# A change to a kernel

A Trainium2 kernel in raw Bass. Each change is traced through the code before it is run; then its result is given, and at the end why.

## The inputs

From the reference program:

~~~python
kernel_name = 'mk_macaron_d1_jaxref_r4_72dc9d'
~~~

The reference program's inputs, by name, type and shape:

~~~text
L0_attn_x: float32 [1, 4096, 256]
L0_attn_W_q: float32 [256, 1024]
L0_attn_W_k: float32 [256, 1024]
L0_attn_W_v: float32 [256, 1024]
L0_attn_W_gate: float32 [256, 1024]
L0_attn_b_gate: float32 [1024]
L0_attn_W_o: float32 [1024, 256]
L0_ffn_router_w: float32 [256, 8]
L0_ffn_router_b: float32 [8]
L0_ffn_w_c_fc: float32 [8, 256, 1024]
L0_ffn_b_c_fc: float32 [8, 1, 1024]
L0_ffn_w_gate: float32 [8, 256, 1024]
L0_ffn_b_gate: float32 [8, 1, 1024]
L0_ffn_w_c_proj: float32 [8, 1024, 256]
L0_ffn_b_c_proj: float32 [8, 1, 256]
~~~

## The kernel

This version passes the check below. Parts that the changes do not touch are left out, as marked.

~~~python
from contextlib import ExitStack
import concourse.bass as bass
from concourse import mybir
ALU = mybir.AluOpType
ACT = mybir.ActivationFunctionType
AX_X = mybir.AxisListType.X
F32 = mybir.dt.float32
F32R = mybir.dt.float32r
BF16 = mybir.dt.bfloat16
U32 = mybir.dt.uint32
P = 128
T = 4096
C = 256
KC = C // P
TILES = T // P
EPS = 1e-5
E = 8
TOPK = 2
HID = 1024
HJ = HID // P
CAP = int(1.2 * TOPK * T // E)
ROWS = E * CAP
PICKS = TOPK * TILES
SKIP = 1 << 17
BIG = 1e30
GROUPS = [(s, min(512, CAP - s)) for s in range(0, CAP, 512)]
GROUP_TILES = [[(o, min(P, n - o)) for o in range(0, n, P)] for _, n in GROUPS]
Y_TILES = sum(len(t) for t in GROUP_TILES)
NG = len(GROUPS)
UNITS = NG * HJ
HEADS = 16
DH = 64
NPAIR = HEADS * DH // P
SUPER = 4
NSUP = TILES // SUPER
QUARTERS = 4
QT = TILES // QUARTERS
SW = SUPER * P
HALF = P // 2
LIMIT = 80.0
BLOCKS = [(0, q * QT, QT) for q in range(QUARTERS)] + [(1, 0, TILES)]
CLEAR_ROWS = 8
CLEAR = CLEAR_ROWS * P
CLEARS = -(-ROWS // CLEAR)
CONSTS = 5
ATT_CLEARS = 8
RING = 16
assert ROWS % CLEAR_ROWS == 0 and NG == 3 and Y_TILES % 2 == 0
class Steps:
    def __init__(self, eng, sem):
        self.eng, self.sem, self.base, self.n = eng, sem, 0, 0
    def after(self, ins):
        ins.then_inc(self.sem, 1)
        self.n += 1
        self.eng.wait_ge(self.sem, self.base + self.n)
    def loop(self, lo, hi, per, body):
        start = self.base + self.n
        with self.eng.Fori(lo, hi) as i:
            self.base, self.n = start + (i - lo) * per, 0
            body(i)
            assert self.n == per, (self.n, per)
        self.base, self.n = start + (hi - lo) * per, 0
def macaron(nc, x_in, w_q, w_k, w_v, w_gate, b_gate, w_o, router_w, router_b,
            w_fc, b_fc, w_g, b_g, w_proj, b_proj, out):
    with ExitStack() as ctx:
        def sb(name, shape, dt=F32):
            return ctx.enter_context(nc.sbuf_tensor(name, shape, dt))
        def sem(name):
            return ctx.enter_context(nc.semaphore(name))
        expert_in = nc.dram_tensor("expert_in", (ROWS, C), F32, kind="Internal").ap()
        expert_out = nc.dram_tensor("expert_out", (ROWS, C), F32, kind="Internal").ap()
        x = sb("x", [P, TILES, C])
        wide = sb("wide", [P, 8192])
        temp = sb("temp", [P, 2048])
        rows = sb("rows", [P, 1024])
        halves = sb("halves", [P, 32768], F32R)
        ident = sb("ident", [P, P])
        causal = sb("causal", [P, P], BF16)
        before = sb("before", [P, P], BF16)
        limit = sb("limit", [P, HALF], BF16)
        rank = sb("rank", [P, E])
        router = sb("router", [P, KC, E])
        router_bias = sb("router_bias", [P, E])
        rstd = sb("rstd", [P, TILES])
        read_slot = sb("read_slot", [P, PICKS], U32)
        weight1 = sb("weight1", [P, TILES])
        weight2 = sb("weight2", [P, TILES])
        bias_fc = sb("bias_fc", [P, E * HJ])
        bias_g = sb("bias_g", [P, E * HJ])
# ... lines 90 to 92 left out
        carry = sb("carry", [P, 2, SUPER + 2])
        spare = sb("spare", [P, P])
        long = sb("long", [1, E], U32)
        def part(t, at, *dims):
            n = 1
            for d in dims:
                n *= d
            v = t[:, at:at + n]
            names = "abc"[:len(dims)]
            if len(dims) == 1:
                return v
            return v.rearrange(f"p ({' '.join(names)}) -> p {' '.join(names)}",
                               **{names[i]: dims[i] for i in range(1, len(dims))})
        xn = part(wide, 0, TILES, C)
        raw_fc = part(wide, 0, KC, HID)
        raw_g = part(wide, 2048, KC, HID)
        raw_proj = part(wide, 4096, HJ, C)
        xg = [part(wide, 6144, 4, C), part(wide, 7168, 4, C)]
        got = part(wide, 0, RING, TOPK, C)
        g_sb = [part(temp, 0, 512), part(temp, 512, 512)]
        hg = [part(temp, 1024, 512), part(temp, 1536, 512)]
        y_sb = part(rows, 0, 2, C)
        y_bias = part(rows, 512, C)
        fc_hi, fc_lo, gw_hi, gw_lo = (part(halves, 2048 * i, KC, HID) for i in range(4))
        pr_hi, pr_lo = (part(halves, 2048 * i, HJ, C) for i in (4, 5))
        s_hi = [part(halves, 12288 + 8192 * i, HJ, 512) for i in range(2)]
        s_lo = [part(halves, 16384 + 8192 * i, HJ, 512) for i in range(2)]
        xt_hi = [part(halves, 28672 + 2048 * i, KC, 512) for i in range(2)]
        xt_lo = [part(halves, 29696 + 2048 * i, KC, 512) for i in range(2)]
        xnt = [part(rows, 0, KC, SW), part(temp, 0, KC, SW)]
        taken = part(temp, 1024, 256)
        hot = part(temp, 1280, 256).bitcast(BF16)
        resume = part(temp, 1536, 128).bitcast(BF16)
        logits = part(temp, 1664, QT, E)
        chosen = part(temp, 1728, QT, E)
        pos = part(temp, 1792, PICKS)
        best = part(temp, 1856, PICKS)
        write_slot = part(temp, 1920, PICKS).bitcast(U32)
        top = [part(temp, 1984, QT), part(temp, 1992, QT)]
        given = [part(temp, 2000, E), part(temp, 2008, E)]
        first_slot = part(temp, 2016, TILES)
        ones = part(spare, 0, P // 2).bitcast(BF16)
        over = part(spare, P // 2, TILES)
        v_sb = part(wide, 0, SUPER, HEADS * DH)
        near = part(wide, 4096, SUPER, 2 * (HALF + 1)).rearrange("p a (h n) -> p a h n", h=2)
        far = part(wide, 4616, SUPER, 2 * (HALF + 1)).rearrange("p a (h n) -> p a h n", h=2)
        qd = [part(wide, 5136, SUPER, P), part(wide, 5648, SUPER, P)]
        kd = part(wide, 6160, SUPER, P)
        prob = [part(wide, 6672, SUPER, P), part(wide, 7184, SUPER, P)]
        stats_now = part(wide, 7696, SUPER, 6)
        mean_now, var_now, rstd_now, step_now = (part(wide, 7720 + SUPER * i, SUPER) for i in range(4))
        kdt = part(temp, 0, SUPER, P)
        state_in = part(temp, 512, SUPER, P)
        state = part(temp, 1024, NPAIR, DH)
        factors = part(temp, 1536, DH * (SUPER + 2))
        states = part(wide, 7736, DH * (SUPER + 2))
        xna = part(rows, 0, SUPER, C)
        raw_w = [part(wide, 2048 * i, 2048) for i in range(4)] + [part(temp, 0, 2048)]
        wq, wk, wz, wv = ([part(halves, 4096 * i, KC, 1024), part(halves, 4096 * i + 2048, KC, 1024)]
                          for i in range(4))
        wo = [part(halves, 16384, NPAIR, C), part(halves, 18432, NPAIR, C)]
        xa = [part(halves, 20480, KC, SW), part(halves, 21504, KC, SW)]
        ot = [part(halves, 22528, NPAIR, SW), part(halves, 26624, NPAIR, SW)]
        got4 = part(halves, 30720, SUPER, TOPK, C).bitcast(F32)
        bank = [ctx.enter_context(nc.psum_tensor(f"bank{i}", [P, 512], F32)) for i in range(8)]
        x_loaded = [sem(f"x_loaded{i}") for i in range(4)]
# ... lines 159 to 177 left out
        slots_made = sem("slots_made")
        scattered = [sem(f"scattered{i}") for i in range(4)]
        fc_staged = sem("fc_staged")
        proj_staged = sem("proj_staged")
        fc_hi_made, fc_split = sem("fc_hi_made"), sem("fc_split")
        proj_hi_made, proj_split = sem("proj_hi_made"), sem("proj_split")
        bias_loaded = sem("bias_loaded")
        xg_loaded = [sem("xg_loaded0"), sem("xg_loaded1")]
        xg_turned = sem("xg_turned")
        xt_hi_made, xt_split = sem("xt_hi_made"), sem("xt_split")
        up_done = sem("up_done")
        g_copied = sem("g_copied")
        hg_made = sem("hg_made")
        silu_made = sem("silu_made")
        s_hi_made, s_split = sem("s_hi_made"), sem("s_split")
        y_done = sem("y_done")
        y_copied = sem("y_copied")
        y_stored = [sem("y_stored0"), sem("y_stored1")]
        rows_got = [sem(f"rows_got{i}") for i in range(RING)]
        row1_added, combined = sem("row1_added"), sem("combined")
        aw_staged = [sem(f"aw_staged{i}") for i in range(5)]
        aw_hi_made, aw_split = sem("aw_hi_made"), sem("aw_split")
        stats4_made, var4_made = sem("stats4_made"), sem("var4_made")
        log_var4_made, rstd4_made = sem("log_var4_made"), sem("rstd4_made")
        att_cleared = sem("att_cleared")
        xna_made, xna_turned = sem("xna_made"), sem("xna_turned")
        xa_hi_made, xa_split = sem("xa_hi_made"), sem("xa_split")
        z_done, q_done, k_done = sem("z_done"), sem("q_done"), sem("k_done")
        z_used, log_made, log_summed = sem("z_used"), sem("log_made"), sem("log_summed")
        near_made, far_made, qk_made = sem("near_made"), sem("far_made"), sem("qk_made")
        v_done, v_copied = sem("v_done"), sem("v_copied")
        k_turned, kdt_copied = sem("k_turned"), sem("kdt_copied")
        scores_done, prob_made = sem("scores_done"), sem("prob_made")
        kv_done, state_ready, state_kept = sem("kv_done"), sem("state_ready"), sem("state_kept")
        o_done, ot_hi_made, ot_split = sem("o_done"), sem("ot_hi_made"), sem("ot_split")
        wo_done, wo_added = sem("wo_done"), sem("wo_added")
        stored = sem("stored")
        block = ctx.enter_context(nc.Block())
        def wait_past(eng, sem_, value):
            if not (isinstance(value, int) and value == 0):
                eng.wait_ge(sem_, value)
        def as_f32(ap):
            return ap.bitcast(F32)
        def has_last_group(eng, e):
            return eng.value_load(long[0:1, bass.ds(e, 1)], min_val=0, max_val=1)
        def passes(hi_lo_a, hi_lo_b):
            (ah, al), (bh, bl) = hi_lo_a, hi_lo_b
            return [(ah, bh), (ah, bl), (al, bh)]
        tok = "(i p) c -> p i c"
        @block.sync
        def _(sp):
# ... lines 229 to 240 left out
            for at in range(0, ROWS, CLEAR):
                n = min(CLEAR, ROWS - at) // CLEAR_ROWS
                sp.dma_start(expert_in[at:at + n * CLEAR_ROWS, :].rearrange("(p a) c -> p (a c)", a=CLEAR_ROWS),
                             as_f32(halves[0:n, 0:CLEAR_ROWS * C])).then_inc(cleared, 16)
            def load_rows(r, e, n):
                u = r * E + e
                wait_past(sp, xg_turned, [u * NG, u * NG, u * NG + 1][n])
                buf = n % 2
                s, m = GROUPS[n]
                full = m // P
                at = e * CAP + s
                sp.dma_start(xg[buf][:, 0:full, :],
                             expert_in[bass.ds(at, full * P), :].rearrange(tok, p=P)).then_inc(xg_loaded[buf], 16)
                if m % P:
                    sp.dma_start(xg[buf][0:m % P, full, :],
                                 expert_in[bass.ds(at + full * P, m % P), :]).then_inc(xg_loaded[buf], 16)
            def stage_fc(r, e):
                wait_past(sp, fc_split, (r * E + e) * 8)
                sp.dma_start(raw_fc, w_fc[e].rearrange("(a p) n -> p a n", p=P)).then_inc(fc_staged, 16)
                sp.dma_start(raw_g, w_g[e].rearrange("(a p) n -> p a n", p=P)).then_inc(fc_staged, 16)
            def stage_proj(r, e):
                wait_past(sp, proj_split, (r * E + e) * 4)
                sp.dma_start(raw_proj, w_proj[e].rearrange("(a p) n -> p a n", p=P)).then_inc(proj_staged, 16)
            def load_bias(r, e):
                sp.dma_start(y_bias, b_proj[e].to_broadcast([P, C])).then_inc(bias_loaded, 16)
            def store_y(r, e, t):
                u = r * E + e
                sp.wait_ge(y_copied, u * Y_TILES + t + 1)
                n = t // 4 if t < 8 else 2
                o, m = GROUP_TILES[n][t - 4 * n]
                at = e * CAP + GROUPS[n][0] + o
                sp.dma_start(expert_out[bass.ds(at, m), :], y_sb[0:m, t % 2, :]).then_inc(y_stored[t % 2], 16)
            def stage_attention(n, *producer):
                w = (w_q, w_k, w_gate, w_v, w_o)[n]
                sp.wait_ge(*producer)
                sp.dma_start(raw_w[n].rearrange("p (a n) -> p a n", a=w.shape[0] // P),
                             w.rearrange("(a p) n -> p a n", p=P)).then_inc(aw_staged[n], 16)
# ... lines 278 to 298 left out
            for r in range(2):
# ... lines 300 to 308 left out
                load_bias(r, 0)
                with sp.Fori(0, E - 1) as e:
                    expert(r, e, False)
                expert(r, E - 1, True)
            with sp.Fori(0, TILES) as i:
                sp.wait_ge(combined, TILES + i + 1)
                sp.dma_start(out[0, bass.ds(i * P, P), :], x[:, bass.ds(i, 1), :].rearrange("p a c -> p (a c)")).then_inc(stored, 16)
            sp.wait_ge(stored, TILES * 16)
        @block.gpsimd
        def _(pool):
            steps = Steps(pool, pool_steps)
            steps.after(nc.gpsimd.memset(ident[:], 0.0))
            steps.after(nc.gpsimd.memset(causal[:], 1.0))
            steps.after(nc.gpsimd.memset(before[:], 1.0))
            nc.gpsimd.affine_select(out=ident[:], in_=ident[:], compare_op=ALU.not_equal, fill=1.0, base=0,
                                    pattern=[[-1, P]], channel_multiplier=1).then_inc(consts_made, 1)
            nc.gpsimd.affine_select(out=causal[:], in_=causal[:], compare_op=ALU.is_ge, fill=0.0, base=0,
                                    pattern=[[1, P]], channel_multiplier=-1).then_inc(consts_made, 1)
            nc.gpsimd.affine_select(out=before[:], in_=before[:], compare_op=ALU.is_gt, fill=0.0, base=0,
                                    pattern=[[1, P]], channel_multiplier=-1).then_inc(consts_made, 1)
            nc.gpsimd.memset(limit[:], LIMIT).then_inc(consts_made, 1)
            nc.gpsimd.iota(rank[:], [[-1, E]], base=E, channel_multiplier=0,
                           allow_small_or_imprecise_dtypes=True).then_inc(consts_made, 1)
            for r in range(2):
                for n, (k, first, tiles) in enumerate(BLOCKS):
                    pool.wait_ge(slots_made, r * len(BLOCKS) + n + 1)
                    if r == 0 and n == 0:
                        pool.wait_ge(cleared, CLEARS * 16)
                    for i in range(first, first + tiles):
                        j = k * TILES + i
                        pool.indirect_dma_start(expert_in,
                                                bass.IndirectOffsetOnAxis(ap=write_slot[:, j:j + 1], axis=0),
                                                xn[:, i, :], None, bounds_check=ROWS - 1,
                                                oob_is_err=False).then_inc(scattered[i // QT], 16)
                for b in range(2):
                    pool.wait_ge(y_stored[b], ((r + 1) * E * Y_TILES // 2 + 1) * 16)
                ring, buffers = (SUPER, got4) if r == 0 else (RING, got)
                for i in range(TILES):
                    if i >= ring:
                        pool.wait_ge(combined, r * TILES + i - ring + 1)
                    for k in range(TOPK):
                        j = k * TILES + i
                        pool.indirect_dma_start(buffers[:, i % ring, k, :], None, expert_out,
                                                bass.IndirectOffsetOnAxis(ap=read_slot[:, j:j + 1], axis=0)
                                                ).then_inc(rows_got[i % ring], 16)
        @block.tensor
        def _(pe):
            pe.wait_ge(consts_made, CONSTS)
            pe.wait_ge(small_loaded, 16 * 5)
            for n, (k, at) in enumerate(((E * HJ, 0), (E * HJ, P), (NPAIR, 2 * P))):
                pe.transpose(bank[n][:, 0:k], rows[0:k, at:at + P], ident[0:k, 0:k]).then_inc(bias_turned, 1)
            def route(r):
                def turn_xn(s):
                    pe.wait_ge(xn_made, (r * NSUP + s + 1) * SUPER)
                    for kc in range(KC):
                        for b in range(SUPER):
                            m = pe.transpose(bank[6 * (s % 2) + kc][:, b * P:(b + 1) * P],
                                             xn[:, s * SUPER + b, kc * P:(kc + 1) * P], ident[:])
                    m.then_inc(xn_turned, 1)
                def count(n):
                    k, first, tiles = BLOCKS[n]
                    cols = slice((k * TILES + first) * E, (k * TILES + first + tiles) * E)
                    pe.wait_ge(hot_made[k], r * QUARTERS + (QUARTERS if k else n + 1))
                    if n:
                        pe.wait_ge(slots_made, r * len(BLOCKS) + n)
                    pe.matmul(bank[3][:, cols], before[:], hot[:, cols], start=True, stop=True)
                    pe.matmul(bank[4][:, cols], ones, hot[:, cols], start=True, stop=True).then_inc(counted, 1)
                turn_xn(0)
                for s in range(NSUP):
                    if s + 1 < NSUP:
                        turn_xn(s + 1)
                    pe.wait_ge(xnt_copied, (r * NSUP + s + 1) * KC)
                    for b in range(SUPER):
                        i = s * SUPER + b
                        for kc in range(KC):
                            m = pe.matmul(bank[(2, 5)[i // QT % 2]][:, i * E:(i + 1) * E], xnt[s % 2][:, kc, b * P:(b + 1) * P],
                                          router[:, kc, :], start=(kc == 0), stop=(kc == KC - 1))
                    m.then_inc(logits_done, 1)
                    if s > 1 and s % 2:
                        count(s // 2 - 1)
                count(QUARTERS - 1)
                count(QUARTERS)
            def turn(r, e, n):
                u = r * E + e
                buf = n % 2
                pe.wait_ge(xg_loaded[buf], [u * 48 + 16, u * 16 + 16, u * 48 + 48][n])
                wait_past(pe, xt_split, u * NG + n)
                for kc in range(KC):
                    for i, (o, m) in enumerate(GROUP_TILES[n]):
                        t = pe.transpose(bank[6 + kc][:, o:o + m], xg[buf][0:m, i, kc * P:(kc + 1) * P],
                                         ident[0:m, 0:m])
                t.then_inc(xg_turned, 1)
            def up(r, e, n, js):
                u = r * E + e
                buf, w = n % 2, GROUPS[n][1]
                if js[0] == 0:
                    pe.wait_ge(xt_split, u * NG + n + 1)
                    if n == 0:
                        pe.wait_ge(fc_split, u * 8 + 8)
                for j in js:
                    unit = n * HJ + j
# ... lines 410 to 418 left out
            def down(r, e, n):
# ... lines 420 to 422 left out
                if n == 0:
                    pe.wait_ge(proj_split, u * 4 + 4)
                for i, (o, m) in enumerate(GROUP_TILES[n]):
                    t = 4 * n + i
                    if t >= 2:
                        pe.wait_ge(y_copied, u * Y_TILES + t - 1)
                    ps = [(j, a, v) for j in range(HJ)
                          for a, v in passes((s_hi[buf], s_lo[buf]), (pr_hi, pr_lo))]
# ... lines 431 to 455 left out
            def attention():
                def turn_x(s):
                    pe.wait_ge(xna_made, s * SUPER + SUPER)
                    for kc in range(KC):
                        for b in range(SUPER):
                            m = pe.transpose(bank[kc][:, b * P:(b + 1) * P], xna[:, b, kc * P:(kc + 1) * P], ident[:])
                    m.then_inc(xna_turned, 1)
                def project(at, w, g):
                    ps = [(kc, a, v) for kc in range(KC) for a, v in passes(w, xa)]
                    for i, (kc, a, v) in enumerate(ps):
                        m = pe.matmul(bank[at][:], a[:, kc, g * P:(g + 1) * P], v[:, kc, :],
                                      start=(i == 0), stop=(i == len(ps) - 1))
                    return m
                def project_z(s, g):
                    project(2, wz, g).then_inc(z_done, 1)
                def project_qk(s, g):
                    project(0, wq, g).then_inc(q_done, 1)
                    project(1, wk, g).then_inc(k_done, 1)
# ... lines 474 to 488 left out
                def scores(s, g):
                    G = s * NPAIR + g
# ... lines 491 to 502 left out
                def additions(s, g):
                    G = s * NPAIR + g
                    pe.wait_ge(kdt_copied, G + 1)
                    if g:
                        pe.wait_ge(state_kept, G)
                    kv = bank[7][:, 0:DH * (SUPER + 2)].rearrange("p (n c) -> p n c", n=DH)
                    for c in range(SUPER):
                        for h in range(2):
                            hp = slice(h * DH, (h + 1) * DH)
                            m = pe.matmul(kv[hp, :, c + 2], kdt[:, c, hp], v_sb[:, c, g * P + h * DH:g * P + (h + 1) * DH],
                                          start=True, stop=True)
                    m.then_inc(kv_done, 1)
                def outputs(s, g):
                    G = s * NPAIR + g
# ... lines 517 to 529 left out
                def out_projection(s):
                    pe.wait_ge(ot_split, s * NPAIR + NPAIR)
                    for b in range(SUPER):
                        if b >= 2:
                            pe.wait_ge(wo_added, s * SUPER + b - 1)
                        ps = [(g, a, v) for g in range(NPAIR) for a, v in passes(ot, wo)]
                        for i, (g, a, v) in enumerate(ps):
                            m = pe.matmul(bank[3 + b % 2][:, 0:C], a[:, g, b * P:(b + 1) * P], v[:, g, :],
                                          start=(i == 0), stop=(i == len(ps) - 1))
                        m.then_inc(wo_done, 1)
                def supertile(s, last):
                    for g in range(NPAIR):
                        G = s * NPAIR + g
# ... lines 543 to 587 left out
        def _(act):
            def copy(o, i):
                return nc.scalar.activation(o, i, ACT.Copy)
            steps = Steps(act, act_steps)
            def deviation(n, tiles):
                act.wait_ge(var_made, n)
                nc.scalar.activation(rstd[:, tiles], rstd[:, tiles], ACT.Sqrt).then_inc(std_made, 1)
            def route(r):
                if r:
                    deviation(QUARTERS + 1, slice(0, TILES))
                for s in range(NSUP):
                    if r == 0 and s % 2 == 0:
                        for q in range(0 if s == 0 else s // 2 + 1, min(s // 2 + 2, QUARTERS)):
                            deviation(q + 1, slice(q * QT, q * QT + QT))
                    act.wait_ge(xn_turned, r * NSUP + s + 1)
                    for kc in range(KC):
                        copy(xnt[s % 2][:, kc, :], bank[6 * (s % 2) + kc][:]).then_inc(xnt_copied, 1)
                act.wait_ge(gap_made, (r + 1) * QUARTERS)
                nc.scalar.activation(weight2[:], weight2[:], ACT.Exp).then_inc(exp_made, 1)
            def split_fc(u, k):
                raw, hi = ((raw_fc, fc_hi), (raw_g, gw_hi))[k // 4]
                at = (slice(None), k % 4 // 2, slice(k % 2 * 512, k % 2 * 512 + 512))
                copy(hi[at], raw[at]).then_inc(fc_hi_made, 1)
            def split_attention(n):
                w = (wq, wk, wz, wv, wo)[n]
                act.wait_ge(aw_staged[n], 16)
                copy(w[0].rearrange("p a n -> p (a n)"), raw_w[n]).then_inc(aw_hi_made, 1)
            def turned(r, e, n):
                w, buf = GROUPS[n][1], n % 2
                act.wait_ge(xg_turned, (r * E + e) * NG + n + 1)
                for kc in range(KC):
                    copy(xt_hi[buf][:, kc, 0:w], bank[6 + kc][:, 0:w]).then_inc(xt_hi_made, 1)
            def expert(r, e, last):
                u = r * E + e
                def gate(unit):
                    w, b, j = GROUPS[unit // HJ][1], unit % 2, unit % HJ
                    act.wait_ge(up_done, u * UNITS + unit + 1)
                    nc.scalar.activation(g_sb[b][:, 0:w], bank[2 + b][:, 0:w], ACT.Identity,
                                         bias=bias_now[:, j:j + 1]).then_inc(g_copied, 1)
                def silu(unit):
                    n, j, b = unit // HJ, unit % HJ, unit % 2
                    w = GROUPS[n][1]
                    act.wait_ge(hg_made, u * UNITS + unit + 1)
                    nc.scalar.activation(hg[b][:, 0:w], hg[b][:, 0:w], ACT.Silu).then_inc(silu_made, 1)
                    act.wait_ge(silu_made, u * UNITS + unit + 1)
                    copy(s_hi[n % 2][:, j, 0:w], hg[b][:, 0:w]).then_inc(s_hi_made, 1)
                def units(lo, hi):
                    gate(lo)
                    for unit in range(lo, hi):
                        if unit + 1 < hi:
                            gate(unit + 1)
                        silu(unit)
                        if unit in (HJ // 2, HJ + HJ // 2):
                            turned(r, e, unit // HJ + 1)
                        if 1 <= unit < 5:
                            k = 2 * (unit - 1)
                            act.wait_ge(proj_staged, u * 16 + 16)
                            copy(pr_hi[:, k:k + 2, :], raw_proj[:, k:k + 2, :]).then_inc(proj_hi_made, 1)
# ... lines 646 to 661 left out
            def attention():
                act.wait_ge(y_done, E * Y_TILES)
                for n in range(2, 5):
                    split_attention(n)
                def log_variance(s):
                    act.wait_ge(var4_made, s + 1)
                    nc.scalar.activation(rstd_now, var_now, ACT.Ln).then_inc(log_var4_made, 1)
                def inverse_deviation(s):
                    act.wait_ge(log_var4_made, s + 1)
                    nc.scalar.activation(rstd_now, rstd_now, ACT.Exp, scale=-0.5).then_inc(rstd4_made, 1)
                def split_x(s):
                    act.wait_ge(xna_turned, s + 1)
                    for kc in range(KC):
                        copy(xa[0][:, kc, :], bank[kc][:]).then_inc(xa_hi_made, 1)
                def log_decay(s, g, first=False):
                    G = s * NPAIR + g
                    act.wait_ge(z_done, G + 1)
                    if not first:
                        act.wait_ge(qk_made, G)
                    gate = far[:, :, :, 0:HALF]
                    z = bank[2][:].rearrange("p (a h n) -> p a h n", h=2, n=HALF)
                    nc.scalar.activation(gate, z, ACT.Exp, scale=-1.0, bias=bias_gate[:, g:g + 1]).then_inc(z_used, 1)
                    act.wait_ge(z_used, G + 1)
                    nc.scalar.activation(gate, gate, ACT.Ln, bias=1.0).then_inc(log_made, 1)
                def decays(s, g):
                    G = s * NPAIR + g
                    act.wait_ge(log_summed, G + 1)
                    n, f = near[:, :, :, 0:HALF], far[:, :, :, 0:HALF]
                    nc.scalar.activation(n, f, ACT.Exp, scale=-1.0).then_inc(near_made, 1)
                    act.wait_ge(near_made, G + 1)
                    nc.scalar.activation(f, f, ACT.Exp).then_inc(far_made, 1)
                def turned_keys(s, g):
                    act.wait_ge(k_turned, s * NPAIR + g + 1)
                    copy(kdt.rearrange("p a n -> p (a n)"), bank[6][:]).then_inc(kdt_copied, 1)
                def split_o(s, g):
                    act.wait_ge(o_done, s * NPAIR + g + 1)
                    copy(ot[0][:, g, :], bank[5][:]).then_inc(ot_hi_made, 1)
                def values(s):
                    for n in range(2 * SUPER):
                        act.wait_ge(v_done, s * 8 + n + 1)
                        copy(v_sb[:, n // 2, n % 2 * 512:n % 2 * 512 + 512], bank[5 + n % 2][:]).then_inc(v_copied, 1)
                        if n == SUPER:
                            log_decay(s, 1)
# ... lines 705 to 747 left out
        def _(dve):
            steps = Steps(dve, dve_steps)
            v = nc.vector
            v.memset(as_f32(halves[:, 0:CLEAR_ROWS * C]), 0.0).then_inc(zero_made, 1)
            dve.wait_ge(small_loaded, 16 * 5)
            dve.wait_ge(consts_made, CONSTS)
# ... lines 754 to 757 left out
            def tile_of(t, i):
                return t[:, bass.ds(i, 1), :].rearrange("p a c -> p (a c)")
            def tile_stats(i):
                return v.bn_stats(tile_of(stats, i), tile_of(x, i))
            def variance(halves_of, mean, var, out_):
                mean1, sq1, mean2, sq2 = (halves_of[:, :, n] for n in (1, 2, 4, 5))
                steps.after(v.tensor_tensor(out_, mean1, mean2, ALU.subtract))
                steps.after(v.tensor_tensor(out_, out_, out_, ALU.mult))
                steps.after(v.tensor_tensor(var, sq1, sq2, ALU.add))
                steps.after(v.tensor_scalar(var, var, 1.0 / C, EPS, ALU.mult, ALU.add))
                steps.after(v.tensor_tensor(mean, mean1, mean2, ALU.add))
                steps.after(v.tensor_scalar(mean, mean, 0.5, None, ALU.mult))
                return v.scalar_tensor_tensor(out_, out_, 0.25, var, ALU.mult, ALU.add)
            def inverse_deviation(n, tiles):
                of = stats[:, tiles, :]
                variance(of, of[:, :, 1], of[:, :, 2], rstd[:, tiles]).then_inc(var_made, 1)
                dve.wait_ge(std_made, n)
                steps.after(v.reciprocal(rstd[:, tiles], rstd[:, tiles]))
            def choose(of, k, q):
# ... lines 777 to 787 left out
                else:
                    picks = hot[:, TILES * E:PICKS * E].rearrange("p (e j) -> p j e", e=E)[:, tiles, :]
                v.tensor_copy(picks, chosen).then_inc(hot_made[k], 1)
            def choices(r, q):
                tiles = slice(q * QT, q * QT + QT)
                of = logits
                dve.wait_ge(logits_done, r * NSUP + 2 * q + 2)
                steps.after(v.tensor_tensor(of, bank[(2, 5)[q % 2]][:, q * QT * E:(q + 1) * QT * E].rearrange("p (i e) -> p i e", e=E),
                                            router_bias[:].unsqueeze(1).to_broadcast([P, QT, E]), ALU.add))
                choose(of, 0, q)
                dve.wait_ge(hot_made[0], r * QUARTERS + q + 1)
                steps.after(v.scalar_tensor_tensor(of, chosen, -BIG, of, ALU.mult, ALU.add))
                choose(of, 1, q)
                v.tensor_tensor(weight2[:, tiles], top[1], top[0], ALU.subtract).then_inc(gap_made, 1)
                dve.wait_ge(gap_made, r * QUARTERS + q + 1)
            def set_resume(tiles):
                t = resume[:, 0:tiles * E]
                steps.after(v.memset(t, 1.0))
                steps.after(v.memset(t.rearrange("p (e j) -> p e j", e=E)[:, :, 0:1], 0.0))
            def give_slots(r, n):
                k, first, tiles = BLOCKS[n]
                picks = slice(k * TILES + first, k * TILES + first + tiles)
                cols = slice(picks.start * E, picks.stop * E)
                t = taken[:, 0:tiles * E]
                by_expert = t.rearrange("p (e j) -> p e j", e=E)
                psum = [bank[i][:, cols].rearrange("p (e j) -> p e j", e=E) for i in (3, 4)]
                ov, fs, at = over[:, 0:tiles], first_slot[:, 0:tiles], pos[:, picks]
                dve.wait_ge(counted, r * len(BLOCKS) + n + 1)
                steps.after(v.tensor_tensor_scan(t, resume[:, 0:tiles * E], bank[4][:, cols], 0.0, ALU.mult, ALU.add))
                earlier, now = given[n % 2], given[(n + 1) % 2]
                steps.after(v.tensor_tensor(now, earlier, by_expert[:, :, tiles - 1], ALU.add))
                steps.after(v.tensor_tensor(by_expert, by_expert, psum[1], ALU.subtract))
                steps.after(v.tensor_tensor(by_expert, by_expert, psum[0], ALU.add))
                steps.after(v.tensor_tensor(by_expert, by_expert, earlier.unsqueeze(2).to_broadcast([P, E, tiles]),
                                            ALU.add))
                steps.after(v.tensor_tensor(t, t, hot[:, cols], ALU.mult))
                steps.after(v.tensor_reduce(at, t.rearrange("p (e j) -> p j e", e=E), AX_X, ALU.add))
                steps.after(v.tensor_scalar(fs, best[:, picks], -float(CAP), float(E * CAP), ALU.mult, ALU.add))
                steps.after(v.tensor_scalar(ov, at, float(CAP), float(SKIP), ALU.is_ge, ALU.mult))
                steps.after(v.tensor_tensor(ov, ov, fs, ALU.add))
                v.tensor_tensor(write_slot[:, picks], ov, at, ALU.add).then_inc(slots_made, 1)
                dve.wait_ge(slots_made, r * len(BLOCKS) + n + 1)
                steps.after(v.tensor_scalar(ov, at, float(CAP - 1), None, ALU.min))
                steps.after(v.tensor_tensor(read_slot[:, picks], ov, fs, ALU.add))
            def route(r):
                def rows_of(q):
                    if r == 0:
                        dve.wait_ge(x_loaded[q], 16)
                        for t in range(q * QT, (q + 1) * QT):
                            v.bn_stats(stats[:, t, :], x[:, t, :]).then_inc(stats_made, 1)
                        dve.wait_ge(stats_made, (q + 1) * QT)
                        inverse_deviation(q + 1, slice(q * QT, (q + 1) * QT))
                    elif q == 0:
                        dve.wait_ge(stats_made, 2 * TILES)
                        inverse_deviation(QUARTERS + 1, slice(0, TILES))
                    for i in range(q * QT, (q + 1) * QT):
                        v.tensor_scalar(xn[:, i, :], x[:, i, :], stats[:, i, 1:2], rstd[:, i:i + 1],
                                        ALU.subtract, ALU.mult).then_inc(xn_made, 1)
                rows_of(0)
                steps.after(v.memset(ones, 1.0))
                steps.after(v.memset(given[0], 0.0))
                set_resume(QT)
                rows_of(1)
                for q in range(QUARTERS):
                    if q + 2 < QUARTERS:
                        rows_of(q + 2)
                    choices(r, q)
                    give_slots(r, q)
                set_resume(TILES)
                give_slots(r, QUARTERS)
                v.tensor_scalar(long[:], given[(QUARTERS + 1) % 2][0:1, :], float(GROUPS[-1][0]), None,
                                ALU.is_gt).then_inc(long_made, 1)
                dve.wait_ge(long_made, r + 1)
                dve.wait_ge(exp_made, r + 1)
                steps.after(v.tensor_scalar(weight1[:], weight2[:], 1.0, None, ALU.add))
                steps.after(v.reciprocal(weight1[:], weight1[:]))
                steps.after(v.scalar_tensor_tensor(weight2[:], weight2[:], 0.5, weight1[:], ALU.mult, ALU.mult))
                steps.after(v.tensor_scalar(weight1[:], weight1[:], 0.5, None, ALU.mult))
            def split_fc(done, k):
                raw, hi, lo = ((raw_fc, fc_hi, fc_lo), (raw_g, gw_hi, gw_lo))[k // 4]
                at = (slice(None), k % 4 // 2, slice(k % 2 * 512, k % 2 * 512 + 512))
                dve.wait_ge(fc_hi_made, done + k + 1)
                v.tensor_tensor(lo[at], raw[at], as_f32(hi[at]), ALU.subtract).then_inc(fc_split, 1)
            def split_attention(n):
                w = (wq, wk, wz, wv, wo)[n]
                dve.wait_ge(aw_hi_made, n + 1)
                v.tensor_tensor(w[1].rearrange("p a n -> p (a n)"), raw_w[n],
                                as_f32(w[0].rearrange("p a n -> p (a n)")), ALU.subtract).then_inc(aw_split, 1)
            def turned(r, e, n):
                w, buf = GROUPS[n][1], n % 2
                for kc in range(KC):
                    dve.wait_ge(xt_hi_made, ((r * E + e) * NG + n) * KC + kc + 1)
                    i = v.tensor_tensor(xt_lo[buf][:, kc, 0:w], bank[6 + kc][:, 0:w],
                                        as_f32(xt_hi[buf][:, kc, 0:w]), ALU.subtract)
                i.then_inc(xt_split, 1)
            def expert(r, e, last):
                u = r * E + e
                def product(unit):
                    w, b, col = GROUPS[unit // HJ][1], unit % 2, e * HJ + unit % HJ
                    dve.wait_ge(g_copied, u * UNITS + unit + 1)
                    if unit >= 2:
                        dve.wait_ge(s_split, u * UNITS + unit - 1)
                    v.scalar_tensor_tensor(hg[b][:, 0:w], bank[b][:, 0:w], bias_fc[:, bass.ds(col, 1)],
                                           g_sb[b][:, 0:w], ALU.add, ALU.mult).then_inc(hg_made, 1)
                def low(unit):
                    n, j, b = unit // HJ, unit % HJ, unit % 2
                    w, buf = GROUPS[n][1], n % 2
                    dve.wait_ge(s_hi_made, u * UNITS + unit + 1)
                    v.tensor_tensor(s_lo[buf][:, j, 0:w], hg[b][:, 0:w], as_f32(s_hi[buf][:, j, 0:w]),
                                    ALU.subtract).then_inc(s_split, 1)
                def project_low(k):
                    dve.wait_ge(proj_hi_made, u * 4 + k + 1)
                    at = (slice(None), slice(2 * k, 2 * k + 2), slice(None))
                    v.tensor_tensor(pr_lo[at], raw_proj[at], as_f32(pr_hi[at]), ALU.subtract).then_inc(proj_split, 1)
                def y_out(t):
                    n = t // 4 if t < 8 else 2
                    m = GROUP_TILES[n][t - 4 * n][1]
                    dve.wait_ge(y_done, u * Y_TILES + t + 1)
                    dve.wait_ge(y_stored[t % 2], (u * (Y_TILES // 2) + t // 2 + 1) * 16)
                    v.tensor_tensor(y_sb[0:m, t % 2, :], bank[4 + t % 2][0:m, 0:C], y_bias[0:m, :],
                                    ALU.add).then_inc(y_copied, 1)
                v.tensor_scalar(bias_now[:], bias_g[:, bass.ds(e * HJ, HJ)], 1.0, None, ALU.mult
                                ).then_inc(bias_set, 1)
# ... lines 911 to 920 left out
                for t in range(4):
                    y_out(t)
                with dve.If(has_last_group(dve, e)):
                    for unit in range(2 * HJ, UNITS):
                        product(unit)
                        if unit > 2 * HJ:
                            low(unit - 1)
                    low(UNITS - 1)
                with dve.Else():
                    dve.drain().then_inc(hg_made, HJ)
                    dve.drain().then_inc(s_split, HJ)
                dve.wait_ge(s_split, (u + 1) * UNITS)
                for t in range(4, Y_TILES):
                    if not last and t < 8:
                        split_fc(u * 8 + 8, 2 * (t - 4))
                        split_fc(u * 8 + 8, 2 * (t - 4) + 1)
                    if not last and t == 8:
                        turned(r, e + 1, 0)
                    if last and r == 0 and t in (6, 8):
                        split_attention((t - 6) // 2)
                    y_out(t)
            def add_rows(r, i, got_rows):
                for k, w in enumerate((weight1, weight2)):
                    ins = v.scalar_tensor_tensor(tile_of(x, i), got_rows[:, k, :], w[:, bass.ds(i, 1)],
                                                 tile_of(x, i), ALU.mult, ALU.add)
                    if k == 0:
                        ins.then_inc(row1_added, 1)
                        dve.wait_ge(row1_added, r * TILES + i + 1)
                    else:
                        ins.then_inc(combined, 1)
            def combine_last():
                with dve.Fori(0, TILES // RING) as o:
                    for b in range(RING):
                        before = TILES // SUPER if b < SUPER else 0
                        dve.wait_ge(rows_got[b], (before + o + 1) * TOPK * 16)
                        add_rows(1, o * RING + b, got[:, b, :, :])
            def attention():
                for n in range(2, 5):
                    split_attention(n)
                dve.wait_ge(aw_split, 5)
                v.memset(state, 0.0).then_inc(att_cleared, 1)
                v.memset(state_in, 0.0).then_inc(att_cleared, 1)
                v.memset(carry[:, :, 0:1], 0.0).then_inc(att_cleared, 1)
                v.memset(bank[7][:, 0:DH * (SUPER + 2)], 0.0).then_inc(att_cleared, 1)
                for t in (near, far):
                    v.memset(t[:, :, 0, HALF:HALF + 1], 1.0).then_inc(att_cleared, 1)
                for h in range(2):
                    v.memset(prob[h][HALF:P, :, 0:HALF], 0.0).then_inc(att_cleared, 1)
                dve.wait_ge(att_cleared, ATT_CLEARS)
                lower, upper = slice(0, HALF), slice(HALF, P)
                def combine(s, b):
                    dve.wait_ge(rows_got[b], (s + 1) * TOPK * 16)
                    add_rows(0, s * SUPER + b, got4[:, b, :, :])
                def statistics(s, b):
                    i = s * SUPER + b
                    dve.wait_ge(combined, i + 1)
                    dve.sem_inc(x_settled, 1)
                    v.bn_stats(stats_now[:, b, :], tile_of(x, i)).then_inc(stats4_made, 1)
                def variances(s):
                    dve.wait_ge(stats4_made, s * SUPER + SUPER)
                    variance(stats_now, mean_now, step_now, var_now).then_inc(var4_made, 1)
                def refine_deviation(s):
                    dve.wait_ge(rstd4_made, s + 1)
                    steps.after(v.tensor_tensor(step_now, rstd_now, rstd_now, ALU.mult))
                    steps.after(v.tensor_tensor(step_now, step_now, var_now, ALU.mult))
                    steps.after(v.tensor_scalar(step_now, step_now, -0.5, 1.5, ALU.mult, ALU.add))
                    steps.after(v.tensor_tensor(rstd_now, rstd_now, step_now, ALU.mult))
                def normalise(s):
                    for b in range(SUPER):
                        v.tensor_scalar(xna[:, b, :], tile_of(x, s * SUPER + b), mean_now[:, b:b + 1],
                                        rstd_now[:, b:b + 1], ALU.subtract, ALU.mult).then_inc(xna_made, 1)
                def split_x(s):
                    for kc in range(KC):
                        dve.wait_ge(xa_hi_made, s * KC + kc + 1)
                        v.tensor_tensor(xa[1][:, kc, :], bank[kc][:], as_f32(xa[0][:, kc, :]),
                                        ALU.subtract).then_inc(xa_split, 1)
                def sum_logs(s, g):
                    dve.wait_ge(log_made, s * NPAIR + g + 1)
                    for c in range(SUPER):
                        for gates in (far[:, c, 0, HALF - 1::-1], far[:, c, 1, 0:HALF]):
                            ins = v.tensor_tensor_scan(gates, gates, limit[:], 0.0, ALU.add, ALU.min)
                    ins.then_inc(log_summed, 1)
                def scaled(s, g):
                    G = s * NPAIR + g
# ... lines 1005 to 1012 left out
                    for o, i, w, part_, at in ((q, bq, far, lower, first), (q, bq, near, upper, second),
                                               (kd, bk, near, lower, first), (kd, bk, far, upper, second)):
                        dve.wait_ge(q_done if o is q else k_done, G + 1)
                        ins = v.tensor_tensor(o[:, :, part_], i[:, :, part_], w[at], ALU.mult)
                    ins.then_inc(qk_made, 1)
                def mask(s, g):
                    G = s * NPAIR + g
# ... lines 1020 to 1030 left out
                def chain(s, g):
                    G = s * NPAIR + g
# ... lines 1033 to 1046 left out
                def split_o(s, g):
                    dve.wait_ge(ot_hi_made, s * NPAIR + g + 1)
                    v.tensor_tensor(ot[1][:, g, :], bank[5][:], as_f32(ot[0][:, g, :]),
                                    ALU.subtract).then_inc(ot_split, 1)
                def add_output(s, b):
                    i = s * SUPER + b
                    dve.wait_ge(wo_done, i + 1)
                    v.tensor_tensor(tile_of(x, i), bank[3 + b % 2][:, 0:C], tile_of(x, i),
                                    ALU.add).then_inc(wo_added, 1)
                def supertile(s, last):
                    for g in range(NPAIR):
# ... lines 1058 to 1116 left out
_INS = ["L0_attn_x", "L0_attn_W_q", "L0_attn_W_k", "L0_attn_W_v", "L0_attn_W_gate", "L0_attn_b_gate",
        "L0_attn_W_o", "L0_ffn_router_w", "L0_ffn_router_b", "L0_ffn_w_c_fc", "L0_ffn_b_c_fc",
        "L0_ffn_w_gate", "L0_ffn_b_gate", "L0_ffn_w_c_proj", "L0_ffn_b_c_proj"]
def kernel(**inputs):
# ... lines 1121 to 1125 left out
    for name in _INS:
        a = _np.ascontiguousarray(inputs[name])
        arrays[f"in_{name}"] = a
        args.append(nc.dram_tensor(f"in_{name}", a.shape, mybir.dt.from_np(a.dtype), kind="ExternalInput").ap())
    args.append(nc.dram_tensor("out_x", (1, T, C), F32, kind="ExternalOutput").ap())
# ... lines 1131 to 1134 left out
~~~

## The check

Each version is built for the chip and then run in the instruction-level simulator with its race detector on. The run must end, and the outputs must be finite and agree with the reference within bounds. A version can fail by a data race, a semaphore race, a deadlock, NaN or inf, wrong values, a read of memory that it has not written, or a refusal by the build. The simulator fills memory that was never written with NaN and refuses most reads of bytes that still belong to an earlier tile.

## Change 1, to the kernel above

~~~diff
--- before.py
+++ after.py
@@ -108,7 +108,7 @@
         raw_g = part(wide, 2048, KC, HID)
         raw_proj = part(wide, 4096, HJ, C)
         xg = [part(wide, 6144, 4, C), part(wide, 7168, 4, C)]
-        got = part(wide, 0, RING, TOPK, C)
+        got = [part(wide, 0, TILES, C), part(halves, 0, TILES, C).bitcast(F32)]
         g_sb = [part(temp, 0, 512), part(temp, 512, 512)]
         hg = [part(temp, 1024, 512), part(temp, 1536, 512)]
         y_sb = part(rows, 0, 2, C)
@@ -133,6 +133,7 @@
         first_slot = part(temp, 2016, TILES)
         ones = part(spare, 0, P // 2).bitcast(BF16)
         over = part(spare, P // 2, TILES)
+        reads = [weight1[:], part(spare, P // 2 + TILES, TILES)]
         v_sb = part(wide, 0, SUPER, HEADS * DH)
         near = part(wide, 4096, SUPER, 2 * (HALF + 1)).rearrange("p a (h n) -> p a h n", h=2)
         far = part(wide, 4616, SUPER, 2 * (HALF + 1)).rearrange("p a (h n) -> p a h n", h=2)
@@ -194,6 +195,7 @@
         y_copied = sem("y_copied")
         y_stored = [sem("y_stored0"), sem("y_stored1")]
         rows_got = [sem(f"rows_got{i}") for i in range(RING)]
+        earlier_got = sem("earlier_got")
         row1_added, combined = sem("row1_added"), sem("combined")
         aw_staged = [sem(f"aw_staged{i}") for i in range(5)]
         aw_hi_made, aw_split = sem("aw_hi_made"), sem("aw_split")
@@ -340,17 +342,34 @@
                                                 bass.IndirectOffsetOnAxis(ap=write_slot[:, j:j + 1], axis=0),
                                                 xn[:, i, :], None, bounds_check=ROWS - 1,
                                                 oob_is_err=False).then_inc(scattered[i // QT], 16)
-                for b in range(2):
-                    pool.wait_ge(y_stored[b], ((r + 1) * E * Y_TILES // 2 + 1) * 16)
-                ring, buffers = (SUPER, got4) if r == 0 else (RING, got)
-                for i in range(TILES):
-                    if i >= ring:
-                        pool.wait_ge(combined, r * TILES + i - ring + 1)
-                    for k in range(TOPK):
-                        j = k * TILES + i
-                        pool.indirect_dma_start(buffers[:, i % ring, k, :], None, expert_out,
-                                                bass.IndirectOffsetOnAxis(ap=read_slot[:, j:j + 1], axis=0)
-                                                ).then_inc(rows_got[i % ring], 16)
+                def gather(into, k, i, landed):
+                    j = k * TILES + i
+                    pool.indirect_dma_start(into, None, expert_out,
+                                            bass.IndirectOffsetOnAxis(ap=read_slot[:, j:j + 1], axis=0)
+                                            ).then_inc(landed, 16)
+                def wait_stored(experts):
+                    for b in range(2):
+                        pool.wait_ge(y_stored[b], (experts * Y_TILES // 2 + 1) * 16)
+                if r == 0:
+                    wait_stored(E)
+                    for i in range(TILES):
+                        if i >= SUPER:
+                            pool.wait_ge(combined, i - SUPER + 1)
+                        for k in range(TOPK):
+                            gather(got4[:, i % SUPER, k, :], k, i, rows_got[i % SUPER])
+                else:
+                    wait_stored(2 * E - 1)
+                    for i in range(TILES):
+                        if i == 0:
+                            pool.wait_ge(fc_split, 2 * E * 8)
+                        elif i == 4096 // C:
+                            pool.wait_ge(proj_split, 2 * E * 4)
+                        elif i == 6144 // C:
+                            pool.wait_ge(xg_turned, 2 * E * NG)
+                        gather(got[0][:, i, :], 0, i, earlier_got)
+                    wait_stored(2 * E)
+                    for i in range(TILES):
+                        gather(got[1][:, i, :], 1, i, rows_got[i % RING])
         @block.tensor
         def _(pe):
             pe.wait_ge(consts_made, CONSTS)
@@ -828,7 +847,7 @@
                 v.tensor_tensor(write_slot[:, picks], ov, at, ALU.add).then_inc(slots_made, 1)
                 dve.wait_ge(slots_made, r * len(BLOCKS) + n + 1)
                 steps.after(v.tensor_scalar(ov, at, float(CAP - 1), None, ALU.min))
-                steps.after(v.tensor_tensor(read_slot[:, picks], ov, fs, ALU.add))
+                steps.after(v.tensor_tensor(reads[k][:, first:first + tiles], ov, fs, ALU.add))
             def route(r):
                 def rows_of(q):
                     if r == 0:
@@ -858,11 +877,21 @@
                 v.tensor_scalar(long[:], given[(QUARTERS + 1) % 2][0:1, :], float(GROUPS[-1][0]), None,
                                 ALU.is_gt).then_inc(long_made, 1)
                 dve.wait_ge(long_made, r + 1)
+                steps.after(v.tensor_tensor(over, reads[0], reads[1], ALU.is_lt))
+                steps.after(v.tensor_tensor(read_slot[:, 0:TILES], reads[0], reads[1], ALU.min))
+                steps.after(v.tensor_tensor(read_slot[:, TILES:PICKS], reads[0], reads[1], ALU.max))
                 dve.wait_ge(exp_made, r + 1)
                 steps.after(v.tensor_scalar(weight1[:], weight2[:], 1.0, None, ALU.add))
                 steps.after(v.reciprocal(weight1[:], weight1[:]))
                 steps.after(v.scalar_tensor_tensor(weight2[:], weight2[:], 0.5, weight1[:], ALU.mult, ALU.mult))
                 steps.after(v.tensor_scalar(weight1[:], weight1[:], 0.5, None, ALU.mult))
+                kept = [first_slot, reads[1]]
+                for k, w in enumerate((weight1, weight2)):
+                    steps.after(v.tensor_tensor(kept[k], w[:], over, ALU.mult))
+                    steps.after(v.tensor_tensor(w[:], w[:], kept[k], ALU.subtract))
+                steps.after(v.tensor_tensor(kept[0], kept[0], weight2[:], ALU.add))
+                steps.after(v.tensor_tensor(weight2[:], kept[1], weight1[:], ALU.add))
+                steps.after(v.tensor_copy(weight1[:], kept[0]))
             def split_fc(done, k):
                 raw, hi, lo = ((raw_fc, fc_hi, fc_lo), (raw_g, gw_hi, gw_lo))[k // 4]
                 at = (slice(None), k % 4 // 2, slice(k % 2 * 512, k % 2 * 512 + 512))
@@ -949,11 +978,17 @@
                     else:
                         ins.then_inc(combined, 1)
             def combine_last():
-                with dve.Fori(0, TILES // RING) as o:
-                    for b in range(RING):
-                        before = TILES // SUPER if b < SUPER else 0
-                        dve.wait_ge(rows_got[b], (before + o + 1) * TOPK * 16)
-                        add_rows(1, o * RING + b, got[:, b, :, :])
+                dve.wait_ge(earlier_got, TILES * 16)
+                for i in range(TILES):
+                    v.scalar_tensor_tensor(x[:, i, :], got[0][:, i, :], weight1[:, i:i + 1], x[:, i, :],
+                                           ALU.mult, ALU.add).then_inc(row1_added, 1)
+                for i in range(TILES):
+                    b = i % RING
+                    earlier = TILES // SUPER * TOPK if b < SUPER else 0
+                    dve.wait_ge(rows_got[b], (earlier + i // RING + 1) * 16)
+                    dve.wait_ge(row1_added, TILES + i + 1)
+                    v.scalar_tensor_tensor(x[:, i, :], got[1][:, i, :], weight2[:, i:i + 1], x[:, i, :],
+                                           ALU.mult, ALU.add).then_inc(combined, 1)
             def attention():
                 for n in range(2, 5):
                     split_attention(n)
~~~

### Trace

1. Hunks in order.
   - `got`: one ring over `wide` becomes two full-size buffers, `wide` 0..8192 and `halves` 0..8192.
   - `reads`: aliases `weight1` and `spare` 96..128.
   - `earlier_got`: a new semaphore.
   - Pool: round 1 gathers pick 0 after 15 experts and pick 1 after 16. It uses `fc_split`, `proj_split`, `xg_turned`, `earlier_got` and `rows_got[i % RING]`, and the `combined` wait is gone.
   - `give_slots`: the read slots go to `reads[k]`.
   - `route`: min and max into `read_slot`, a mask in `over`, then a weight swap through `first_slot` and `reads[1]`.
   - `combine_last`: unrolled into two passes.

2. Constants: CAP = int(1.2*2*4096/8) = 1228. The groups are 512, 512 and 204, with 4+4+2 tiles, so Y_TILES = 10. TILES = 32, PICKS = 64 and RING = 16.

3. Space and aliases. `part(wide, 0, TILES, C)` is 32*256 = 8192 elements, all of `wide`. The `halves` part is also 8192 elements, the bytes of fc_hi, fc_lo, gw_hi and gw_lo. `over` is `spare` 64..96 and `reads[1]` is 96..128, which ends exactly at P = 128. `ones` is 0..64. No overlap and no growth in SBUF.

4. Are the slot values right? With rank E - e, `fs` = E*CAP - best*CAP = e*CAP, and `min(at, CAP - 1)` keeps the slot inside its expert's range. The two picks have different experts, because the first is pushed down by `-BIG` before the second choice. The smaller slot is therefore in expert 0..6 and the two are never equal. The largest value, 9823, is exact in fp32. The U32 output of an fp32 min or max has the same kind of conversion as the removed add into `read_slot`.

5. Is `weight1` free as scratch? Its slots are written in `give_slots` and read by the is_lt, min and max steps. It is next overwritten by `weight2 + 1.0`. Each of these goes through `steps.after`, which waits for completion. In round 1 its earlier readers in the attention combine are behind the `combined` waits in `statistics`. BLOCKS covers `reads[0]` in four quarters and `reads[1]` in one block of 32, so every column is written before the min.

6. Weight swap. With `over` = 1: kept0 = w1, weight1 = 0, kept1 = w2, weight2 = 0; then kept0 stays w1, weight2 = w2 and weight1 = w1. With `over` = 0: kept0 = 0 + w2 and weight2 = 0 + w1, so the weights are exchanged. Multiplying by 0 or 1 and adding zero is exact. `first_slot` is `temp` 2016..2048, inside hg[1], which DVE's own `product` writes first, later in program order. The in-place and scratch steps are all waited.

7. The early wait: `wait_stored(15)` asks for (75 + 1)*16 = 1216 on each y_stored. Can expert 15's stores help to fill it? Its first store on a parity needs `y_copied`, and `y_out` first waits `(15*5 + 0 + 1)*16` = 1216 on that same semaphore. One store per parity is in flight, so 1216 means the earlier ones have landed. The rows gathered first belong to experts 0..6, while expert 7's later stores go to rows 8596 and up. The addresses actually touched in `expert_out` are disjoint.

8. Early writes into `wide`. Tiles 0..15 cover 0..4096 behind `fc_split` 128 = 16*8, and DVE's split itself waited for ACT's hi copy. Tiles 16..23 cover 4096..6144 behind `proj_split` 64 = 16*4. Tiles 24..31 cover xg behind `xg_turned` 48 = 16*3.
   Could a short last group leave a load in flight at 48? The deciding branch of the tensor expert body is left out. However, `load_rows` for n = 0 reuses xg[0] on exactly the count `u * NG`, so for the same bytes that count already has to cover the previous expert's n = 2 load.

9. Late writes into `halves` 0..8192: `wait_stored(2 * E)`, 81*16 per parity, follows the last y copies, hence the last down and up matmuls. The fc weights have no later reader.

10. The first pass of `combine_last`: `earlier_got` takes 32 DMAs of 16, and DVE waits for 512, the full sum. No partial value is used. `row1_added` reaches 32 in round 0 and 64 here, and the second pass waits 33..64, in DVE order.

11. The second pass and `rows_got`. Pool issues
    `gather(got[1][:, i, :], 1, i, rows_got[i % RING])` for i = 0..31 with no wait in the loop. The removed code had `pool.wait_ge(combined, r * TILES + i - ring + 1)` before the 17th gather. DVE waits `(earlier + i // RING + 1) * 16`.
    By hand, b = 4: earlier = 0. Gather 4 adds 16 and gather 20 adds 16 to rows_got[4]. The wait for i = 4 is 16 and for i = 20 is 32.
    b = 0: round 0 left 8*2 = 16 DMAs, 256. The wait for i = 0 is 272 and for i = 16 is 288. b = 15: the waits are 16 at i = 15 and 32 at i = 31. The totals agree, so nothing hangs.

12. Can the wait of 16 on rows_got[4] be met by increments of gather 20? Gather 20 is issued behind gather 4 with only Pool's issue order between them. DVE's consumption of tile 4 no longer gates it. The Trainium skill's page on DMA says that a transfer's +16 is sixteen separate +1 writes from engines that finish independently, and that two DMAs in flight on one semaphore can let a wait pass before the first has landed. It also says that placing both on one queue is no substitute for a wait. So 10 increments from gather 4 and 6 from gather 20 satisfy 16, and DVE may read bytes of got[1] tile 4 that have not landed.

13. Does another line order gather 20 after tile 4's wait? `combined` is now read in round 1 only by the store loop on sync. Pool's last wait before the loop is `wait_stored(2 * E)`, ahead of gather 0. No line closes it, for any of the sixteen semaphores. The fifteen gathers between make a bad interleaving less likely but do not order it.

14. Weighing. Slots, weight swap, buffer reuse and totals hold. What remains is the shared `rows_got` semaphores, where a wait at the halfway value can be met by either of two gathers in flight. It exists on every schedule in which Pool runs ahead, and nothing holds Pool back. The second danger is the early gather from `expert_out` beside expert 7's stores, disjoint in the rows touched. The same missing order would also be a data race on got[1], but the ambiguous wait comes first. The forecast is a semaphore race, with some doubt as to whether the detector takes gathers of one queue as ordered.

Verdict before the run: it fails with a semaphore race (chance of passing: 27 in 100).

### Result

The version failed with a semaphore race.

~~~text
SemaphoreRace: DVE (I-10049) waits for semaphore $154 rows_got0 >= 272, which can be met by Pool (I-1227) (incremented it to 272) and also by Pool (I-1275) (incremented it to 288): on hardware the wait may pass after either.
~~~

## Trying a fix

Step 12 found this fault. In the message, rows_got0 >= 272 is `combine_last`'s wait for tile 0, and Pool's I-1227 and I-1275 are the gathers of tiles 0 and 16. As step 13 says, nothing holds the second back. The wait must count both.

~~~diff
--- before.py
+++ after.py
@@ -986,5 +986,5 @@
                     b = i % RING
                     earlier = TILES // SUPER * TOPK if b < SUPER else 0
-                    dve.wait_ge(rows_got[b], (earlier + i // RING + 1) * 16)
+                    dve.wait_ge(rows_got[b], (earlier + TILES // RING) * 16)
                     dve.wait_ge(row1_added, TILES + i + 1)
                     v.scalar_tensor_tensor(x[:, i, :], got[1][:, i, :], weight2[:, i:i + 1], x[:, i, :],
~~~

Each wait now asks for the final total, 288 for b = 0..3 and 32 for the others, so every increment is needed and none is ambiguous. Pool issues all 32 gathers without waiting for `combined`, so no cycle arises, and `got[1]` holds every tile separately. The main remaining risk is a hidden data race: the pick 0 gathers name all of `expert_out` while the last expert still stores, although the rows touched are disjoint. Chance of passing: 77 in 100.

The patched version passed the check.

The run confirms that a wait for the full total clears the message; the patched version was not run on a chip. "The wait must count both" is too strong: a separate semaphore per tile would also serve. The patch cures the fault but adds more order than the data needs: combining tile 0 now also waits for tile 16's gather, and so on to tiles 15 and 31, which gives up that overlap. Pool's run-ahead stays. The run also passed the early gathers that the forecast doubted.

## Why change 1 failed

The deciding rule is in the Trainium skill's DMA page: a transfer's 16 increments come from engines that finish independently, so two transfers in flight on one semaphore can satisfy a wait early. For such transfers, an increment that a wait does not count is safe only when it is ordered after the wait, or after the increments that the wait counted.

Before the change, `pool.wait_ge(combined, r * TILES + i - ring + 1)` gave the first of these orders: a slot's next gathers started only after its tile was combined. The page reports stale data on trn2 from such sharing, so a chip is exposed too; this kernel on a chip is not run.

The trace in hindsight. The forecast was right. Steps 11 to 13 decided it: the missing `combined` wait, two gathers in flight on one semaphore, and no other line that orders them. Step 11 miscounts one detail: the removed `combined` wait first stood before the two gathers of tile 16, the 33rd and 34th of that loop, and not before its 17th gather. Its conclusion does not depend on that. The result settles the doubt in step 14 about gathers of one queue: the checker does not take their issue order as ordering the increments. The second danger, the early gather beside expert 7's stores, stays in the patched version, which passed, so the check does not object to it. Step 8 rests partly on left-out tensor lines for `xg_turned`, and step 5 partly on left-out DVE attention lines; the patched version keeps both accesses.

To carry over. When a wait is dropped, as here where a ring buffer becomes full-size, check whether it also kept two DMAs from being in flight on one semaphore. A wait that counts only some of their increments is then ambiguous, unless another line orders the others after the wait or after the increments that it counts.
